# Edge pass, attention-hop kinds: gather-buffer zeroing, gather form and the waits that free the ring slots

A Trainium2 kernel in raw Bass, reviewed for correctness before it was run.

## The reference

~~~python
import numpy as np
import jax
import jax.numpy as jnp
def _softmax(x, axis=-1):
    return jax.nn.softmax(x, axis=axis)
def _gelu(x):
    return jax.nn.gelu(x, approximate=True)
def _silu(x):
    return jax.nn.silu(x)
def _sigmoid(x):
    return jax.nn.sigmoid(x)
def _layernorm(x, axis=-1, eps=1e-05):
    m = jnp.mean(x, axis=axis, keepdims=True)
    v = jnp.var(x, axis=axis, keepdims=True)
    return (x - m) / jnp.sqrt(v + eps)
def _scatter_add(tgt, idx, src, axis=0):
    return tgt.at[idx].add(src)
def _segment_sum(src, seg, n):
    return jax.ops.segment_sum(src, seg, n)
kernel_name = 'mk_gnn_resnorm_d4_gnn_r64_1dfcb5'
def setup_inputs(seed: int=0):
    np.random.seed(seed)
    _w = jnp.asarray
    def _rec_inputs():
        import jax
        import jax.numpy as jnp
        _gk = jax.random.key(seed)
        x = -0.000202 + 1 * jax.random.normal(jax.random.fold_in(_gk, 1), (100000, 64), jnp.float32)
        src = jax.random.randint(jax.random.fold_in(_gk, 2), (50000,), 0, 100000, jnp.int32)
        dst = jax.random.randint(jax.random.fold_in(_gk, 3), (50000,), 0, 100000, jnp.int32)
        _o = jnp.argsort(dst, stable=True)
        src = src[_o]
        dst = dst[_o]
        edge_type_200 = jax.random.randint(jax.random.fold_in(_gk, 12), (50000,), 0, 200, jnp.int32)
        edge_weight = jax.random.uniform(jax.random.fold_in(_gk, 13), (50000,), jnp.float32, 0.0, 1)
        return (x, src, dst, edge_type_200, edge_weight)
    x, src, dst, edge_type_200, edge_weight = _rec_inputs()
    def _L0_gnn_setup():
        import jax, jax.numpy as jnp
        import numpy as np
        N_ENTITIES = 100000
        N_EDGES = 500000
        N_RELATIONS = 200
        DIM = 64
        HEADS = 4
        POW_ITER = 5
        ALPHA = 0.1
        LEAKY_SLOPE = 0.01
        EPS = 1e-16
        def _segment_softmax(scores, seg_ids, num_segments):
            m = jax.ops.segment_max(scores, seg_ids, num_segments=num_segments)
            e = jnp.exp(scores - m[seg_ids])
            denom = jax.ops.segment_sum(e, seg_ids, num_segments=num_segments)
            return e / (denom[seg_ids] + EPS)
        key = jax.random.key(seed)
        ks = jax.random.split(key, 11)
        scale = 0.1
        return {'entity_embed': jax.random.normal(ks[0], (N_ENTITIES, DIM), jnp.float32), 'relation_embed': jax.random.normal(ks[1], (N_RELATIONS, DIM), jnp.float32), 'W_h': jax.random.normal(ks[2], (DIM, HEADS * DIM), jnp.float32) * scale, 'W_t': jax.random.normal(ks[3], (DIM, HEADS * DIM), jnp.float32) * scale, 'W_r': jax.random.normal(ks[4], (DIM, HEADS * DIM), jnp.float32) * scale, 'att_h': jax.random.normal(ks[5], (HEADS, DIM), jnp.float32) * scale, 'att_t': jax.random.normal(ks[6], (HEADS, DIM), jnp.float32) * scale, 'att_r': jax.random.normal(ks[7], (HEADS, DIM), jnp.float32) * scale, 'W_o': jax.random.normal(ks[8], (HEADS * DIM, DIM), jnp.float32) * scale, 'edge_index': jax.random.randint(ks[9], (2, N_EDGES), 0, N_ENTITIES, jnp.int64), 'edge_type': jax.random.randint(ks[10], (N_EDGES,), 0, N_RELATIONS, jnp.int64)}
    _L0_gnn_all = _L0_gnn_setup()
    _L0_gnn_in = {k: v for k, v in _L0_gnn_all.items() if k in ('relation_embed', 'W_h', 'W_t', 'W_r', 'att_h', 'att_t', 'att_r', 'W_o')}
    del _L0_gnn_all
    def _L1_gnn_setup():
        import jax, jax.numpy as jnp
        import numpy as np
        N = 100000
        E = 12500
        D = 64
        NUM_ROUNDS = 4
        EPS = 1e-05
        key = jax.random.key(seed)
        k0, k1, k2 = jax.random.split(key, 3)
        x = jax.random.normal(k0, (N, D), dtype=jnp.float32)
        edge_index = jax.random.randint(k1, (2, E), 0, N, dtype=jnp.int32)
        W = jax.random.normal(k2, (D, D), dtype=jnp.float32) * (1.0 / np.sqrt(D))
        b = jnp.zeros((D,), dtype=jnp.float32)
        gamma = jnp.ones((D,), dtype=jnp.float32)
        beta = jnp.zeros((D,), dtype=jnp.float32)
        return {'x': x, 'edge_index': edge_index, 'W': W, 'b': b, 'gamma': gamma, 'beta': beta, 'num_rounds': NUM_ROUNDS}
    _L1_gnn_all = _L1_gnn_setup()
    _L1_gnn_in = {k: v for k, v in _L1_gnn_all.items() if k in ('W', 'b', 'gamma', 'beta')}
    del _L1_gnn_all
    def _L2_gnn_setup():
        import jax, jax.numpy as jnp
        import numpy as np
        N_NODES = 100000
        N_EDGES_DIR = 12500
        F_IN = 64
        F_OUT = 64
        K = 3
        def _cheb_forward(x, edge_weight, W, bias, edge_index):
            row, col = (edge_index[0], edge_index[1])
            n = x.shape[0]
            deg = jax.ops.segment_sum(edge_weight, row, num_segments=n)
            safe_deg = jnp.where(deg > 0, deg, 1.0)
            dinv = jnp.where(deg > 0, jax.lax.rsqrt(safe_deg), 0.0)
            w = -dinv[row] * edge_weight * dinv[col]
            def prop(t):
                return jax.ops.segment_sum(w[:, None] * t[col], row, num_segments=n)
            Tx0 = x
            out = Tx0 @ W[0]
            Tx1 = prop(Tx0)
            out = out + Tx1 @ W[1]
            for k in range(2, W.shape[0]):
                Tx2 = 2.0 * prop(Tx1) - Tx0
                out = out + Tx2 @ W[k]
                Tx0, Tx1 = (Tx1, Tx2)
            return out + bias
        key = jax.random.key(seed)
        k1, k2, k3, k4, k5 = jax.random.split(key, 5)
        src = jax.random.randint(k1, (N_EDGES_DIR,), 0, N_NODES)
        dst = jax.random.randint(k2, (N_EDGES_DIR,), 0, N_NODES)
        dst = jnp.where(dst == src, (dst + 1) % N_NODES, dst)
        edge_index = jnp.stack([jnp.concatenate([src, dst]), jnp.concatenate([dst, src])])
        edge_weight = jnp.ones((2 * N_EDGES_DIR,), jnp.float32)
        x = jax.random.normal(k3, (N_NODES, F_IN), jnp.float32)
        W = jax.random.normal(k4, (K, F_IN, F_OUT), jnp.float32) * (1.0 / np.sqrt(F_IN * K))
        bias = jax.random.normal(k5, (F_OUT,), jnp.float32) * 0.01
        return {'x': x, 'edge_index': edge_index, 'edge_weight': edge_weight, 'W': W, 'bias': bias}
    _L2_gnn_all = _L2_gnn_setup()
    _L2_gnn_in = {k: v for k, v in _L2_gnn_all.items() if k in ('W', 'bias')}
    del _L2_gnn_all
    def _L3_gnn_setup():
        import jax, jax.numpy as jnp
        import numpy as np
        N = 100000
        E = 25000
        D = 64
        O = 64
        BN_EPS = 1e-05
        key = jax.random.key(seed)
        ks = jax.random.split(key, 8)
        x = jax.random.normal(ks[0], (N, D), dtype=jnp.float32)
        edge_index = jax.random.randint(ks[1], (2, E), 0, N, dtype=jnp.int64)
        s = 1.0 / np.sqrt(D)
        W_lin = jax.random.uniform(ks[2], (D, D), jnp.float32, -s, s)
        b_lin = jax.random.uniform(ks[3], (D,), jnp.float32, -s, s)
        eps = jnp.zeros((1,), jnp.float32)
        W1 = jax.random.uniform(ks[4], (D, D), jnp.float32, -s, s)
        gamma = jnp.ones((D,), jnp.float32)
        beta = jnp.zeros((D,), jnp.float32)
        W2 = jax.random.uniform(ks[5], (O, D), jnp.float32, -s, s)
        return {'x': x, 'edge_index': edge_index, 'W_lin': W_lin, 'b_lin': b_lin, 'eps': eps, 'W1': W1, 'gamma': gamma, 'beta': beta, 'W2': W2}
    _L3_gnn_all = _L3_gnn_setup()
    _L3_gnn_in = {k: v for k, v in _L3_gnn_all.items() if k in ('W_lin', 'b_lin', 'eps', 'W1', 'gamma', 'beta', 'W2')}
    del _L3_gnn_all
    return {'x': x, 'src': src, 'dst': dst, 'edge_type_200': edge_type_200, 'edge_weight': edge_weight, 'L0_gnn_relation_embed': _L0_gnn_in['relation_embed'], 'L0_gnn_W_h': _L0_gnn_in['W_h'], 'L0_gnn_W_t': _L0_gnn_in['W_t'], 'L0_gnn_W_r': _L0_gnn_in['W_r'], 'L0_gnn_att_h': _L0_gnn_in['att_h'], 'L0_gnn_att_t': _L0_gnn_in['att_t'], 'L0_gnn_att_r': _L0_gnn_in['att_r'], 'L0_gnn_W_o': _L0_gnn_in['W_o'], 'L1_gnn_W': _L1_gnn_in['W'], 'L1_gnn_b': _L1_gnn_in['b'], 'L1_gnn_gamma': _L1_gnn_in['gamma'], 'L1_gnn_beta': _L1_gnn_in['beta'], 'L2_gnn_W': _L2_gnn_in['W'], 'L2_gnn_bias': _L2_gnn_in['bias'], 'L3_gnn_W_lin': _L3_gnn_in['W_lin'], 'L3_gnn_b_lin': _L3_gnn_in['b_lin'], 'L3_gnn_eps': _L3_gnn_in['eps'], 'L3_gnn_W1': _L3_gnn_in['W1'], 'L3_gnn_gamma': _L3_gnn_in['gamma'], 'L3_gnn_beta': _L3_gnn_in['beta'], 'L3_gnn_W2': _L3_gnn_in['W2']}
def reference(x, src, dst, edge_type_200, edge_weight, L0_gnn_relation_embed, L0_gnn_W_h, L0_gnn_W_t, L0_gnn_W_r, L0_gnn_att_h, L0_gnn_att_t, L0_gnn_att_r, L0_gnn_W_o, L1_gnn_W, L1_gnn_b, L1_gnn_gamma, L1_gnn_beta, L2_gnn_W, L2_gnn_bias, L3_gnn_W_lin, L3_gnn_b_lin, L3_gnn_eps, L3_gnn_W1, L3_gnn_gamma, L3_gnn_beta, L3_gnn_W2):
    import jax
    import jax.numpy as jnp
    def _L0_gnn_ref(entity_embed, relation_embed, W_h, W_t, W_r, att_h, att_t, att_r, W_o, edge_index, edge_type):
        import jax, jax.numpy as jnp
        import numpy as np
        N_ENTITIES = 100000
        N_EDGES = 500000
        N_RELATIONS = 200
        DIM = 64
        HEADS = 4
        POW_ITER = 5
        ALPHA = 0.1
        LEAKY_SLOPE = 0.01
        EPS = 1e-16
        def _segment_softmax(scores, seg_ids, num_segments):
            m = jax.ops.segment_max(scores, seg_ids, num_segments=num_segments)
            e = jnp.exp(scores - m[seg_ids])
            denom = jax.ops.segment_sum(e, seg_ids, num_segments=num_segments)
            return e / (denom[seg_ids] + EPS)
        head_ids, tail_ids = (edge_index[0], edge_index[1])
        Wh = (entity_embed[head_ids] @ W_h).reshape(-1, HEADS, DIM)
        Wt = (entity_embed[tail_ids] @ W_t).reshape(-1, HEADS, DIM)
        Wr = (relation_embed[edge_type] @ W_r).reshape(-1, HEADS, DIM)
        s_h = jnp.sum(jnp.tanh(Wh) * att_h[None], axis=-1)
        s_t = jnp.sum(jnp.tanh(Wt) * att_t[None], axis=-1)
        s_r = jnp.sum(jnp.tanh(Wr) * att_r[None], axis=-1)
        scores = jax.nn.leaky_relu(s_h + s_t + s_r, negative_slope=LEAKY_SLOPE)
        att = _segment_softmax(scores, head_ids, N_ENTITIES)
        A = (1.0 - ALPHA) * att
        Z0 = entity_embed[:, None, :]
        Z_init = jnp.broadcast_to(Z0, (N_ENTITIES, HEADS, DIM))
        def step(Z, _):
            msgs = A[:, :, None] * Z[tail_ids]
            Z_new = jax.ops.segment_sum(msgs, head_ids, num_segments=N_ENTITIES) + ALPHA * Z0
            return (Z_new, None)
        Z, _ = jax.lax.scan(step, Z_init, None, length=POW_ITER)
        out = Z.reshape(N_ENTITIES, HEADS * DIM) @ W_o
        return out
    def _L1_gnn_ref(x, edge_index, W, b, gamma, beta, num_rounds):
        import jax, jax.numpy as jnp
        import numpy as np
        N = 100000
        E = 12500
        D = 64
        NUM_ROUNDS = 4
        EPS = 1e-05
        n = x.shape[0]
        loops = jnp.arange(n, dtype=edge_index.dtype)
        src = jnp.concatenate([edge_index[0], loops])
        dst = jnp.concatenate([edge_index[1], loops])
        deg = jax.ops.segment_sum(jnp.ones_like(dst, dtype=x.dtype), dst, num_segments=n)
        dis = jnp.where(deg > 0, jax.lax.rsqrt(deg), 0.0)
        norm = dis[src] * dis[dst]
        for _ in range(num_rounds):
            h = x @ W
            msgs = h[src] * norm[:, None]
            agg = jax.ops.segment_sum(msgs, dst, num_segments=n) + b
            mu = agg.mean(axis=-1, keepdims=True)
            var = agg.var(axis=-1, keepdims=True)
            x = (agg - mu) * jax.lax.rsqrt(var + EPS) * gamma + beta
        return x
    def _L2_gnn_ref(x, edge_index, edge_weight, W, bias):
        import jax, jax.numpy as jnp
        import numpy as np
        N_NODES = 100000
        N_EDGES_DIR = 12500
        F_IN = 64
        F_OUT = 64
        K = 3
        def _cheb_forward(x, edge_weight, W, bias, edge_index):
            row, col = (edge_index[0], edge_index[1])
            n = x.shape[0]
            deg = jax.ops.segment_sum(edge_weight, row, num_segments=n)
            safe_deg = jnp.where(deg > 0, deg, 1.0)
            dinv = jnp.where(deg > 0, jax.lax.rsqrt(safe_deg), 0.0)
            w = -dinv[row] * edge_weight * dinv[col]
            def prop(t):
                return jax.ops.segment_sum(w[:, None] * t[col], row, num_segments=n)
            Tx0 = x
            out = Tx0 @ W[0]
            Tx1 = prop(Tx0)
            out = out + Tx1 @ W[1]
            for k in range(2, W.shape[0]):
                Tx2 = 2.0 * prop(Tx1) - Tx0
                out = out + Tx2 @ W[k]
                Tx0, Tx1 = (Tx1, Tx2)
            return out + bias
        return _cheb_forward(x, edge_weight, W, bias, edge_index)
    def _L3_gnn_ref(x, edge_index, W_lin, b_lin, eps, W1, gamma, beta, W2):
        import jax, jax.numpy as jnp
        import numpy as np
        N = 100000
        E = 25000
        D = 64
        O = 64
        BN_EPS = 1e-05
        dst, src = (edge_index[0], edge_index[1])
        h = x @ W_lin.T + b_lin
        message = jax.nn.relu(h[src])
        aggregate = jax.ops.segment_sum(message, dst, num_segments=x.shape[0])
        z = x * (1.0 + eps) + aggregate
        z1 = z @ W1.T
        mean = jnp.mean(z1, axis=0)
        var = jnp.mean((z1 - mean) ** 2, axis=0)
        zn = (z1 - mean) * jax.lax.rsqrt(var + BN_EPS) * gamma + beta
        out = jax.nn.relu(zn) @ W2.T
        return out
    edge_index = jnp.stack([src, dst])
    x = _layernorm(x + _L0_gnn_ref(x, L0_gnn_relation_embed, L0_gnn_W_h, L0_gnn_W_t, L0_gnn_W_r, L0_gnn_att_h, L0_gnn_att_t, L0_gnn_att_r, L0_gnn_W_o, edge_index, edge_type_200), axis=-1)
    x = _layernorm(x + _L1_gnn_ref(x, edge_index, L1_gnn_W, L1_gnn_b, L1_gnn_gamma, L1_gnn_beta, 4), axis=-1)
    x = _layernorm(x + _L2_gnn_ref(x, edge_index, edge_weight, L2_gnn_W, L2_gnn_bias), axis=-1)
    x = _layernorm(x + _L3_gnn_ref(x, edge_index, L3_gnn_W_lin, L3_gnn_b_lin, L3_gnn_eps, L3_gnn_W1, L3_gnn_gamma, L3_gnn_beta, L3_gnn_W2), axis=-1)
    return x
_drawn_inputs = setup_inputs
def setup_inputs(seed=0):
    import zlib
    import numpy as np
    out = dict(_drawn_inputs(seed))
    spreads = {'L1_gnn_b': (0.0, 0.1),
     'L1_gnn_gamma': (1.0, 0.2),
     'L1_gnn_beta': (0.0, 0.1),
     'L3_gnn_gamma': (1.0, 0.2),
     'L3_gnn_beta': (0.0, 0.272)}
    factors = {'L0_gnn_relation_embed': 3.984,
     'L0_gnn_W_h': 6.226,
     'L0_gnn_W_t': 3.755,
     'L0_gnn_W_r': 3.719,
     'L0_gnn_att_h': 6.692,
     'L0_gnn_att_t': 3.852,
     'L0_gnn_att_r': 3.701,
     'L2_gnn_bias': 8.0,
     'L3_gnn_b_lin': 4.049}
    for name, (base, spread) in spreads.items():
        noise = np.random.default_rng([zlib.crc32(name.encode()), seed]).standard_normal(out[name].shape)
        drawn = base * np.exp(spread * noise) if base else spread * noise
        out[name] = jnp.asarray(drawn.astype(out[name].dtype))
    for name, factor in factors.items():
        out[name] = (out[name] * factor).astype(out[name].dtype)
    return out
~~~

## The kernel before

This version passed the check below.

Parts that the change does not touch are left out, as marked.

~~~python
from contextlib import ExitStack, contextmanager
import concourse.bass as bass
from concourse import mybir
P = 128
N = 100000
E = 50000
D = 64
H = 4
R = 200
BLK = 256
NBLK = 392
NP = BLK * NBLK
J = NP // P
TILES = 392
EP = TILES * P
CT = 7
SPAN = 512
HALF = EP // 2
HCOL = TILES // 2
MID = 50176
HSIZE = 1 << 15
FAR = 29 * 256
CH = CT * P
PAIRS = TILES // (2 * CT)
RING = 4
ROUNDS = TILES // (RING * CT)
Q = 98
BIG = float(1 << 20)
NONE = float(EP)
ALU = mybir.AluOpType
ACT = mybir.ActivationFunctionType
AX = mybir.AxisListType
# ... lines 33 to 69 left out
SPENT = []
@contextmanager
def semaphore(nc, name):
    handle = nc.alloc_semaphore(name=name)
# ... lines 74 to 81 left out
def lasting_tensors(nc, ctx, t, w):
    t.ident = ctx.enter_context(nc.sbuf_tensor("ident", [P, P], F32))
    t.ones = ctx.enter_context(nc.sbuf_tensor("ones", [P, P], F32))
    t.bn = ctx.enter_context(nc.sbuf_tensor("bn", [P, 2], F32))
    weight_tensors(nc, ctx, t, w)
def tensors(nc, ctx, t):
    def sb(name, shape, dt=F32):
        return ctx.enter_context(nc.sbuf_tensor(name, shape, dt))
    def dram(name, shape, dt=F32):
        return nc.dram_tensor(name, shape, dt).ap()
# ... lines 92 to 100 left out
    t.got_s, t.got_t = (ctx.enter_context(semaphore(nc, n)) for n in ("got_s", "got_t"))
# ... lines 102 to 105 left out
def constants(nc, t):
    with ExitStack() as ctx:
        diff = ctx.enter_context(nc.sbuf_tensor("diff", [P, BLK], I32))
        row = ctx.enter_context(nc.sbuf_tensor("row", [P, NBLK], I32))
        made = ctx.enter_context(semaphore(nc, "iotas_made"))
# ... lines 111 to 127 left out
def histogram(nc, t, w, lo, hi):
    B, TURN = CT, TILES // (2 * CT)
    with ExitStack() as ctx:
        def sb(name, shape, dt=F32):
            return ctx.enter_context(nc.sbuf_tensor(name, shape, dt))
        def sem(name):
            return ctx.enter_context(semaphore(nc, name))
# ... lines 135 to 140 left out
        ps = ctx.enter_context(nc.psum_tensor("hist_ps", [P, 8, 512], F32))
        XC = 28
# ... lines 143 to 150 left out
        block = ctx.enter_context(nc.Block())
        def part(table, m):
            return table.rearrange("(p j) w -> p j w", p=P)[:, m * (J // XC):(m + 1) * (J // XC), :]
        @block.gpsimd
# ... lines 155 to 157 left out
        def _(dve):
            nc.vector.memset(zeros[:], 0.0).then_inc(zero, 1)
            clear(dve)
            c = Chain(dve, chain)
# ... lines 162 to 193 left out
        def _(pe_):
# ... lines 195 to 199 left out
            for k in range(2):
# ... lines 201 to 215 left out
                nc.tensor.matmul(ps[:, 7, 0:NBLK], t.ones[:], cnt[:, k, 0, :], start=True, stop=False)
                nc.tensor.matmul(ps[:, 7, 0:NBLK], t.beforef[:], cnt[:, k, 1, :], start=False, stop=True).then_inc(pe, 1)
                for a, source in enumerate((node[:, 0],) if k == 0 else (cnt[:, 1], node[:, 1])):
                    for g in range(4):
# ... lines 220 to 226 left out
        def _(act):
            act.wait_ge(ends_in, 16)
            for m in range(XC):
# ... lines 230 to 232 left out
                nc.scalar.copy(wide[:, m % 2, :, D], ends[:, m * (J // XC):(m + 1) * (J // XC)])
                nc.scalar.copy(wide[:, m % 2, :, 0:D], narrow[:, m % 2]).then_inc(x_wide, 1)
                act.wait_ge(x_wide, m + 1)
                act.dma_start(part(t.xe, m), wide[:, m % 2]).then_inc(x_out[m % 2], 16)
# ... lines 237 to 255 left out
UNDER_SCORES = 27
UNDER_SCAN = 11
UNDER_HOP = 250
EARLY = 330
TURNS = 7
def payload_rows(nc, t, rows, k, columns, done):
    for n in columns:
        nc.gpsimd.indirect_dma_start(out=rows[:, n, :], out_offset=None, in_=t.pay,
                                     in_offset=bass.IndirectOffsetOnAxis(t.place[:, k, n:n + 1], 0)).then_inc(done, 16)
def make_keys(nc, t, key, w, lo, hi, y, flip, arrays):
    with ExitStack() as ctx:
        def sb(name, shape, dt=F32):
            return ctx.enter_context(nc.sbuf_tensor(f"mk_{name}", shape, dt))
        def sem(name):
            return ctx.enter_context(semaphore(nc, f"mk_{name}"))
# ... lines 271 to 317 left out
def order_keys(nc, t, key, w, y, z, flip, raw):
    with ExitStack() as ctx:
        def sb(name, shape, dt=F32):
            return ctx.enter_context(nc.sbuf_tensor(f"ok_{name}", shape, dt))
        def sem(name):
            return ctx.enter_context(semaphore(nc, f"ok_{name}"))
# ... lines 324 to 326 left out
        across = ctx.enter_context(nc.psum_tensor("ok_across", [P, 1024], F32))
        along = ctx.enter_context(nc.psum_tensor("ok_along", [P, 1024], F32))
# ... lines 329 to 346 left out
        def _(dve):
            nc.vector.memset(blank[:], 0.0).then_inc(blank_made, 1)
            nc.vector.memset(raw[:], -3.0e38).then_inc(low, 1)
            c = Chain(dve, chain)
# ... lines 351 to 380 left out
        def _(act):
# ... lines 382 to 390 left out
            for tab in (t.edges_a, t.edges_b, t.cheb_rows):
                act.dma_start(tab[EP:EP + P, :], blank[:, 0:tab.shape[1]]).then_inc(cleared, 16)
                clears += 1
            for tab in (t.sum0, t.x3a[NP:NP + 512, :]):
                rows = tab.rearrange("(p r) w -> p (r w)", p=P)
                for a in range(0, rows.shape[1], blank.shape[1]):
                    b = min(rows.shape[1], a + blank.shape[1])
                    act.dma_start(rows[:, a:b], blank[:, 0:b - a]).then_inc(cleared, 16)
                    clears += 1
            act.wait_ge(cleared, 16 * clears)
# ... lines 401 to 416 left out
def read_keys(nc, t, raw):
    with ExitStack() as ctx:
        size = ctx.enter_context(nc.sbuf_tensor("rk_size", [P, 2, TILES + 2], F32))
        top = ctx.enter_context(nc.sbuf_tensor("rk_top", [P, 2, TILES + 2], I32))
        node = ctx.enter_context(nc.sbuf_tensor("rk_node", [P, 3, 2, TILES + 2], F32))
        chain = ctx.enter_context(semaphore(nc, "rk_chain"))
# ... lines 423 to 445 left out
def sort_edges(nc, t, w):
    with ExitStack() as ctx2:
        def sb(name, shape, dt=F32):
            return ctx2.enter_context(nc.sbuf_tensor(name, shape, dt))
        lo, hi = sb("digit_lo", [P, 2, TILES]), sb("digit_hi", [P, 2, TILES])
        with ExitStack() as c2:
            key = c2.enter_context(nc.sbuf_tensor("keys_i", [P, 3, TILES], I32))
            wt = c2.enter_context(nc.sbuf_tensor("weights_in", [P, TILES], F32))
            y, z = (c2.enter_context(nc.sbuf_tensor(n, [P, 2, SPAN], F32)) for n in ("sort_a", "sort_b"))
            raw = c2.enter_context(nc.sbuf_tensor("sorted_raw", [P, 2, TILES + 2], F32))
            flip = c2.enter_context(nc.sbuf_tensor("sort_flip", [P, TURNS + 1], F32))
# ... lines 457 to 460 left out
def add_tensors(nc, ctx, t):
    def sb(name, shape, dt=F32):
        return ctx.enter_context(nc.sbuf_tensor(name, shape, dt))
    def dram(name, shape, dt=F32):
        return nc.dram_tensor(name, shape, dt).ap()
# ... lines 466 to 495 left out
def segment_scan(nc, t, name, factor, adds, outs, reverse, biggest=False, under=None):
    C = len(adds)
# ... lines 498 to 502 left out
    with ExitStack() as ctx:
        ends = ctx.enter_context(nc.sbuf_tensor(f"{name}_ends", [P, 2, C], F32))
        across = ctx.enter_context(nc.sbuf_tensor(f"{name}_across", [C, 4, P], F32))
        into = ctx.enter_context(nc.sbuf_tensor(f"{name}_into", [P, C], F32))
        whole = ctx.enter_context(nc.sbuf_tensor(f"{name}_whole", [P, 1], F32))
        ps = ctx.enter_context(nc.psum_tensor(f"{name}_ps", [P, 3, 512], F32))
        chain = ctx.enter_context(semaphore(nc, f"{name}_chain"))
        turned = ctx.enter_context(semaphore(nc, f"{name}_turned"))
# ... lines 511 to 545 left out
def to_tiles(nc, t, name, rows, outs):
    F = len(rows)
    with ExitStack() as ctx:
        flat = ctx.enter_context(nc.sbuf_tensor(f"{name}_flat", [Q, F, 4, P], F32))
        ps = ctx.enter_context(nc.psum_tensor(f"{name}_ps", [P, 2, 512], F32))
        loaded = ctx.enter_context(semaphore(nc, f"{name}_loaded"))
        turned = ctx.enter_context(semaphore(nc, f"{name}_turned"))
        read = ctx.enter_context(semaphore(nc, f"{name}_read"))
# ... lines 554 to 572 left out
def edge_fields(nc, t):
    with ExitStack() as ctx:
        def sb(name, shape, dt=F32):
            return ctx.enter_context(nc.sbuf_tensor(name, shape, dt))
# ... lines 577 to 590 left out
        with ExitStack() as c2:
            ps = c2.enter_context(nc.psum_tensor("field_ps", [P, 3, 512], F32))
            chain = c2.enter_context(semaphore(nc, "field_chain"))
            stored = c2.enter_context(semaphore(nc, "fields_stored"))
            types_ok = c2.enter_context(semaphore(nc, "types_ok"))
            firsts_ok = c2.enter_context(semaphore(nc, "firsts_ok"))
            turned = c2.enter_context(semaphore(nc, "firsts_turned"))
            types_turned = c2.enter_context(semaphore(nc, "types_turned"))
            types_kept = c2.enter_context(semaphore(nc, "types_kept"))
            made = c2.enter_context(semaphore(nc, "row_made"))
# ... lines 601 to 671 left out
    with ExitStack() as ctx:
        tmp = ctx.enter_context(nc.sbuf_tensor("dinv_tmp", [P, 2, TILES], F32))
        chain = ctx.enter_context(semaphore(nc, "dinv_chain"))
        root = ctx.enter_context(semaphore(nc, "dinv_root"))
# ... lines 676 to 700 left out
def weight_tensors(nc, ctx, t, w):
    def sb(name, shape, dt=F32):
        return ctx.enter_context(nc.sbuf_tensor(name, shape, dt))
# ... lines 704 to 722 left out
def weights(nc, c2, t, w, ps):
    def tmp(name, shape):
        return c2.enter_context(nc.sbuf_tensor(name, shape, F32))
    def sem(name):
        return c2.enter_context(semaphore(nc, name))
# ... lines 728 to 827 left out
def edge_scores(nc, t, x):
    with ExitStack() as ctx:
        def sb(name, shape, dt=F32):
            return ctx.enter_context(nc.sbuf_tensor("sc_" + name, shape, dt))
        def sem(name):
            return ctx.enter_context(semaphore(nc, "sc_" + name))
# ... lines 834 to 844 left out
        psx = ctx.enter_context(nc.psum_tensor("sc_psx", [P, 2, 512], F32))
        psz = ctx.enter_context(nc.psum_tensor("sc_psz", [P, 2, 2, 512], F32))
        pss = ctx.enter_context(nc.psum_tensor("sc_pss", [P, 2, 512], F32))
# ... lines 848 to 856 left out
        def _(pool):
            nc.gpsimd.iota(relid_i[:], [[R // 2, 2]], base=0, channel_multiplier=1).then_inc(ids, 1)
            for n in range(2 * PAIRS):
# ... lines 860 to 863 left out
                for c in range(CT):
                    at = slice(n * CT + c, n * CT + c + 1)
                    for rows, by, cols in ((x, t.s_col, slice(0, D)), (t.xe, t.t_col, slice(D, 2 * D + 1))):
                        pool.indirect_dma_start(out=got[:, u, c, cols], out_offset=None, in_=rows,
                                                in_offset=bass.IndirectOffsetOnAxis(by[:, at], 0)).then_inc(gathered[u], 16)
            payload_rows(nc, t, t.raw, 1, range(UNDER_SCORES), t.got_t)
        @block.sync
        def _(sp):
            @skewed(sp, PAIRS, 2)
            def _(ago):
# ... lines 874 to 878 left out
                for i, u in ago(0):
                    sp.wait_ge(gathered[u], (i + 1) * 32 * CT)
                    sp.sem_inc(sp_passed, 1)
                    sp.dma_start(t.x_dst[bass.ds(i * 2 + u, 1)].rearrange("o p (c d) -> p (o c) d", c=CT),
# ... lines 883 to 908 left out
        def _(dve):
# ... lines 910 to 913 left out
            def _(ago):
                for i, u in ago(0):
                    dve.wait_ge(gathered[u], (i + 1) * 32 * CT)
                    dve.wait_ge(turned[u], i + 1)
                    wait(dve, summed[u], i)
# ... lines 919 to 932 left out
        def _(pe):
            @skewed(pe, PAIRS, 1)
            def _(ago):
                for i, u in ago(0):
                    pe.wait_ge(gathered[u], (i + 1) * 32 * CT)
                    wait(pe, xt_ready[1 - u], i + u)
                    for c in range(CT):
# ... lines 940 to 975 left out
def edge_softmax(nc, t):
    with ExitStack() as ctx:
        def sb(name, shape, dt=F32):
            return ctx.enter_context(nc.sbuf_tensor("sm_" + name, shape, dt))
# ... lines 980 to 1001 left out
        with ExitStack() as c2:
            ready = c2.enter_context(semaphore(nc, "sm_ready"))
# ... lines 1004 to 1017 left out
        with ExitStack() as c2:
            chain = c2.enter_context(semaphore(nc, "sm_chain"))
# ... lines 1020 to 1026 left out
def edge_pass(nc, t, name, kind, runs, span, fix, table=None, idx=None, put=None, target=None):
    heads = kind in ("heads", "heads_out")
    W = H * D if heads else D
    G = table.shape[1] if table is not None else 0
    O = target.shape[1]
    beside = D if kind == "gin" else 0
    turned = kind in ("heads_out", "cheb2")
    C = {"heads_out": 2, "cheb2": 1}.get(kind, 0)
    M = C * P if turned else W
# ... lines 1036 to 1040 left out
    with ExitStack() as ctx:
        def sb(n, shape, dt=F32):
            return ctx.enter_context(nc.sbuf_tensor(f"{name}_{n}", shape, dt))
        def sem(n):
            return ctx.enter_context(semaphore(nc, f"{name}_{n}"))
        def sems(n):
            return [sem(n + str(u)) for u in range(RING)]
        def psum(n, shape):
            return ctx.enter_context(nc.psum_tensor(f"{name}_{n}", shape, F32))
# ... lines 1050 to 1056 left out
        runs_now = sb("runs_now", [P, 2, CT])
        if table is not None:
            got = sb("got", [P, RING, CT, G])
        if heads and table is not None:
            zeros = sb("zeros", [P, CT, G])
        if side is not None:
            sides = sb("side", [P, 2, CT, D])
        if turned:
# ... lines 1065 to 1074 left out
        side_in, product, out_ready = sems("side_in"), sems("product"), sems("out_ready")
        stored, msg_kept, own_in = sems("stored"), sems("msg_kept"), sems("own_in")
        linked, blank, added = sem("linked"), sem("blank"), sem("added")
        runs_ready, side_scaled, zeroed = sems("runs_ready"), sems("side_scaled"), sems("zeroed")
        rt_done, rt_read, gt_done, gt_read, lin_done = sem("rt_done"), sem("rt_read"), sem("gt_done"), sem("gt_read"), sem("lin_done")
        into_summed, into_ready, into_added = sem("into_summed"), sem("into_ready"), sem("into_added")
        sp_passed, pe_passed, setup = sem("sp_passed"), sem("pe_passed"), sem("setup")
# ... lines 1082 to 1098 left out
        def _(pool):
            def gather(n):
                i, u = n // RING, n % RING
                if heads:
                    pool.wait_ge(zeroed[u], i + 1)
                elif kind == "gin":
                    wait(pool, gt_done, n + 1 - RING)
                elif own_msg:
                    wait(pool, msg_ready[u], i)
                else:
                    wait(pool, linked, (n + 1 - RING) * CT)
                for c in range(CT):
                    at = bass.IndirectOffsetOnAxis(idx[:, n * CT + c:n * CT + c + 1], 0)
                    if heads:
                        pool.indirect_dma_start(out=got[:, u, c, :], out_offset=None, in_=table, in_offset=at,
                                                bounds_check=EP - 1, oob_is_err=False).then_inc(gathered[u], 16)
                    else:
                        pool.indirect_dma_start(out=got[:, u, c, :], out_offset=None, in_=table, in_offset=at
                                                ).then_inc(gathered[u], 16)
            def scatter(n):
                i, u = n // RING, n % RING
                pool.wait_ge(*finished(i, u))
                if beside:
                    pool.wait_ge(own_in[u], (i + 1) * 16)
                for c in range(CT):
                    pool.indirect_dma_start(out=target, out_offset=bass.IndirectOffsetOnAxis(put[:, n * CT + c:n * CT + c + 1], 0),
                                            in_=out[:, u % 2, c, :], in_offset=None, bounds_check=NP - 1,
                                            oob_is_err=False).then_inc(stored[u], 16)
            if table is None:
                payload_rows(nc, t, t.raw, 1, range(UNDER_SCORES + 4 * UNDER_SCAN, UNDER_HOP), t.got_t)
# ... lines 1129 to 1138 left out
            pool.indirect_dma_start(out=target, out_offset=bass.IndirectOffsetOnAxis(fix[:, 0:1], 0),
                                    in_=add[:], in_offset=None, compute_op=ALU.add).then_inc(into_added, 16)
            pool.wait_ge(into_added, 16)
        @block.sync
        def _(sp):
            if side is not None or not nodes or beside:
                @staged(sp, ROUNDS, RING, 1)
                def _(ago):
# ... lines 1147 to 1159 left out
                    if not nodes:
                        for i, u in ago(1):
                            at = bass.ds(order(i, u) * CT, CT)
                            sp.wait_ge(*finished(i, u))
                            sp.sem_inc(sp_passed, 1)
                            sp.dma_start(target[0:EP, :].rearrange("(p j) w -> p j w", p=P)[:, at, :], out[:, u % 2]).then_inc(stored[u], 16)
        @block.vector
        def _(dve):
            if kind == "gin":
                nc.vector.memset(gt[:], 1.0)
                nc.vector.tensor_copy(lin[0:D, :], t.lin[:]).then_inc(setup, 1)
                dve.wait_ge(setup, 17)
            if heads and table is not None:
                nc.vector.memset(zeros[:], 0.0)
            nc.vector.memset(acc[:, 1, CT - 1, 0:M], 0.0).then_inc(blank, 1)
            dve.wait_ge(blank, 1)
            @staged(dve, ROUNDS, RING, late)
            def _(ago):
                for i, u in ago(0):
                    at = bass.ds(order(i, u) * CT, CT)
                    if table is not None:
                        dve.wait_ge(gathered[u], (i + 1) * 16 * CT)
                    if side is not None and not banks:
                        dve.wait_ge(side_in[u], (i + 1) * 16)
                    if heads:
# ... lines 1185 to 1190 left out
                        elif banks:
                            g = got[:, u].rearrange("p c (h d) -> p c h d", h=H)
                            m = ps_m[:, 0:CT * W].rearrange("p (c h d) -> p c h d", c=CT, h=H)
                            scaled = ps_side[:, u % 2, 0:CT * D].rearrange("p (c d) -> p c d", c=CT)
                            dve.wait_ge(side_scaled[u], i + 1)
                            wait(dve, linked, order(i, u) * CT)
                            nc.vector.tensor_tensor(m, four(scaled), g, ALU.add).then_inc(added, 1)
                            dve.wait_ge(added, order(i, u) + 1)
                            nc.vector.tensor_tensor(m, m, att, ALU.mult).then_inc(msg_ready[u], 1)
                        else:
                            def head(a, h):
                                return a[:, :, h * D:(h + 1) * D]
                            for h in range(H):
                                ins = nc.vector.scalar_tensor_tensor(head(msg[:, u % 2], h), sides[:, u % 2], 0.1, head(got[:, u], h),
                                                                     ALU.mult, ALU.add)
                            ins.then_inc(added, 1)
                            dve.wait_ge(added, order(i, u) + 1)
                            for h in range(H):
                                ins = nc.vector.scalar_tensor_tensor(head(msg[:, u % 2], h), head(msg[:, u % 2], h), 1.0,
# ... lines 1210 to 1212 left out
                    if kind == "cheb1":
                        past(dve, msg_kept, i, u, 2, 16)
                        nc.vector.tensor_tensor(scale[:, u % 2], got[:, u, :, D], t.w_col[:, at], ALU.mult).then_inc(added, 1)
                        dve.wait_ge(added, order(i, u) + 1)
                        nc.vector.scalar_tensor_tensor(msg[:, u % 2], got[:, u, :, 0:D], 1.0, scale[:, u % 2].unsqueeze(2).to_broadcast([P, CT, D]),
                                                       ALU.mult, ALU.mult).then_inc(msg_ready[u], 1)
# ... lines 1219 to 1235 left out
                    if own_msg:
                        dve.wait_ge(msg_ready[u], i + 1)
                    dve.wait_ge(runs_ready[u], i + 1)
                    terms = ps_m[:, 0:CT * W].rearrange("p (c w) -> p c w", c=CT) if banks else (msg[:, u % 2] if own_msg else got[:, u])
                    for c in range(CT):
# ... lines 1241 to 1261 left out
            WI = D if kind in ("heads_out", "gin") else O
            if O > WI:
                nc.vector.memset(add[:], 0.0).then_inc(blank, 1)
                dve.wait_ge(blank, 2)
            dve.wait_ge(into_summed, 1)
            nc.vector.tensor_copy(add[:, beside:beside + WI], ps_into[:, 0:WI]).then_inc(into_ready, 1)
        @block.scalar
        def _(act):
            if kind == "gin":
                act.dma_start(lin[D:D + 1, :], t.b_lin).then_inc(setup, 16)
            if heads and table is not None:
                act.wait_ge(blank, 1)
                for u in range(RING):
                    nc.scalar.copy(got[:, u], zeros[:]).then_inc(zeroed[u], 1)
            @repeat(act, ROUNDS)
            def _(i):
                for u in range(RING):
                    at = bass.ds(order(i, u) * CT, CT)
                    wait(act, *msg_used(i, u))
                    nc.scalar.copy(runs_now[:, u % 2], runs[:, at]).then_inc(runs_ready[u], 1)
                    if banks:
                        act.wait_ge(side_in[u], (i + 1) * 16)
                        wait(act, added, order(i, u) - 1)
                        nc.scalar.activation(ps_side[:, u % 2, 0:CT * D], sides[:, u % 2].rearrange("p c d -> p (c d)"), ACT.Identity,
                                             scale=0.1).then_inc(side_scaled[u], 1)
                    if heads and table is not None:
                        act.wait_ge(added, order(i, u) + 1)
                        nc.scalar.copy(got[:, u], zeros[:]).then_inc(zeroed[u], 1)
                    if kind == "cheb1":
                        act.wait_ge(msg_ready[u], i + 1)
                        act.dma_start(t.cheb_msg[bass.ds(order(i, u), 1)].rearrange("o p e -> p (o e)"),
# ... lines 1293 to 1309 left out
        def _(pe):
            if kind == "gin":
                pe.wait_ge(setup, 17)
            if kind == "gin" or turned:
                @repeat(pe, ROUNDS)
                def _(i):
                    for u in range(RING):
                        if kind == "gin":
                            pe.wait_ge(gathered[u], (i + 1) * 16 * CT)
                            wait(pe, gt_read, order(i, u))
                            pe.sem_inc(pe_passed, 1)
# ... lines 1321 to 1346 left out
            WI = D if kind in ("heads_out", "gin") else O
# ... lines 1348 to 1358 left out
T = 14
TD = T * D
STEPS = J // (2 * T)
KEPT = 22
EPS = 1e-5
def chunk(table, i, u, width=D):
    return table[0:NP, :].rearrange("(p j) w -> p j w", p=P)[:, bass.ds((i * 2 + u) * T, T), 0:width]
def per_node(col):
# ... lines 1367 to 1369 left out
def dense_pass(nc, t, name, kind, src, add, weight, outs, bias=None, x1=None):
    gathered_in = kind in ("round", "join")
    with ExitStack() as ctx:
        def sb(n, shape, dt=F32):
            return ctx.enter_context(nc.sbuf_tensor(f"{name}_{n}", shape, dt))
        def sems(n):
            return [ctx.enter_context(semaphore(nc, f"{name}_{n}{u}")) for u in range(2)]
        A = add.shape[1]
# ... lines 1378 to 1387 left out
        if bias is not None:
# ... lines 1389 to 1391 left out
            bias_chain = ctx.enter_context(semaphore(nc, f"{name}_bias_chain"))
        banks = 1 if kind == "join" else 2
        ps_t = ctx.enter_context(nc.psum_tensor(f"{name}_ps_t", [P, banks, 1024], F32))
        ps_v = ctx.enter_context(nc.psum_tensor(f"{name}_ps_v", [P, banks, 1024], F32))
# ... lines 1396 to 1401 left out
        if kind == "join":
# ... lines 1403 to 1408 left out
            ps_g = ctx.enter_context(nc.psum_tensor(f"{name}_ps_g", [P, 2, 1024], F32))
            in2_ok, r_ready, g_product = sems("in2_ok"), sems("r_ready"), sems("g_product")
            folded = ctx.enter_context(semaphore(nc, f"{name}_folded"))
            rsq_ready, r_summed, r_var, r_root, r_inv = (sems("rsq_ready"), sems("r_summed"), sems("r_var"), sems("r_root"),
                                                         sems("r_inv"))
        bias_turned, bias_ok = (ctx.enter_context(semaphore(nc, f"{name}_{n}")) for n in ("bias_turned", "bias_ok"))
        sp_passed = ctx.enter_context(semaphore(nc, f"{name}_sp_passed"))
        block = ctx.enter_context(nc.Block())
        TURN, PROD, NORM, SHIFT, JOIN = (2, 3, 4, 5, 6) if gathered_in else (1, 2, 3, 4, None)
        deep = {"first": 5, "cheb": 5, "round": 7, "join": 9}[kind]
        @block.sync
        def _(sp):
            @skewed(sp, STEPS, deep)
            def _(ago):
                for i, u in ago(0):
                    if gathered_in:
                        wait(sp, added[u], i)
                    else:
                        wait(sp, turned[u], i)
# ... lines 1428 to 1457 left out
        def _(pool):
# ... lines 1459 to 1464 left out
            def _(ago):
# ... lines 1466 to 1473 left out
                if gathered_in:
# ... lines 1475 to 1478 left out
                    for i, u in ago(0):
                        pool.wait_ge(in0_ok[u], (i + 1) * 16)
                        pool.wait_ge(in1_ok[u], (i + 1) * 16)
                        wait(pool, turned[u], i)
                        nc.gpsimd.tensor_tensor(g[:, u], in0[:, u], in1[:, u], ALU.add).then_inc(added[u], 1)
        @block.vector
        def _(dve):
# ... lines 1486 to 1519 left out
            def _(ago):
# ... lines 1521 to 1531 left out
                if gathered_in:
                    for i, u in ago(1):
                        dve.wait_ge(added[u], i + 1)
                        nc.vector.tensor_tensor(g[:, u], g[:, u], per_node(t.dis[:, bass.ds((i * 2 + u) * T, T)]),
                                                ALU.mult).then_inc(g_ready[u], 1)
# ... lines 1537 to 1641 left out
        def _(act):
            @skewed(act, STEPS, JOIN if kind == "join" else NORM)
            def _(ago):
# ... lines 1645 to 1651 left out
                for i, u in ago(TURN):
                    act.wait_ge(turned[u], i + 1)
                    wait(act, (g_product if kind == "join" else product)[u], i)
                    nc.scalar.copy(gt[:, u], ps_t[:, u % banks, 0:TD]).then_inc(gt_ready[u], 1)
                for i, u in ago(PROD):
                    if gathered_in:
# ... lines 1658 to 1669 left out
def node_degrees(nc, t):
    with ExitStack() as c2:
        tmp = c2.enter_context(nc.sbuf_tensor("deg_tmp", [P, 4, J], F32))
        index = c2.enter_context(nc.sbuf_tensor("deg_index", [P, J], I32))
        loaded = c2.enter_context(semaphore(nc, "deg_loaded"))
        chain = c2.enter_context(semaphore(nc, "deg_chain"))
        root = c2.enter_context(semaphore(nc, "deg_root"))
# ... lines 1677 to 1703 left out
def gin_first(nc, t, x3a, z1t, kept):
    with ExitStack() as ctx:
        def sb(n, shape, dt=F32):
            return ctx.enter_context(nc.sbuf_tensor(f"bn_{n}", shape, dt))
        def sem(n):
            return ctx.enter_context(semaphore(nc, f"bn_{n}"))
# ... lines 1710 to 1715 left out
        ps_t = ctx.enter_context(nc.psum_tensor("bn_ps_t", [P, 2, 1024], F32))
        ps_z = ctx.enter_context(nc.psum_tensor("bn_ps_z", [P, 2, 1024], F32))
# ... lines 1718 to 1773 left out
        def _(act):
            def step(i, stays):
                for u in range(2):
                    act.wait_ge(turned[u], i + 1)
                    wait(act, product[u], i)
                    nc.scalar.copy(gt[:, u], ps_t[:, u, 0:TD]).then_inc(gt_ready[u], 1)
                for u in range(2):
                    c = bass.ds(i * 2 + u, 1)
# ... lines 1782 to 1826 left out
def gin_last(nc, t, x3, z1t, kept, out):
    with ExitStack() as ctx:
        def sb(n, shape, dt=F32):
            return ctx.enter_context(nc.sbuf_tensor(f"last_{n}", shape, dt))
        def sem(n):
            return ctx.enter_context(semaphore(nc, f"last_{n}"))
# ... lines 1833 to 1836 left out
        ps_v = ctx.enter_context(nc.psum_tensor("last_ps_v", [P, 2, 1024], F32))
# ... lines 1838 to 1928 left out
CHUNKS = TILES // T
OWN = D + 3
def round_tensors(nc, ctx, t):
    def sb(name, shape, dt=F32):
        return ctx.enter_context(nc.sbuf_tensor(name, shape, dt))
    def dram(name, shape, dt=F32):
        return nc.dram_tensor(name, shape, dt).ap()
# ... lines 1936 to 1960 left out
def round_weights(nc, t, w):
    with ExitStack() as ctx:
        def sb(n, shape, dt=F32):
            return ctx.enter_context(nc.sbuf_tensor("rw_" + n, shape, dt))
        def sem(n):
            return ctx.enter_context(semaphore(nc, "rw_" + n))
# ... lines 1967 to 1970 left out
        ps = ctx.enter_context(nc.psum_tensor("rw_ps", [P, 2, 512], F32))
# ... lines 1972 to 1979 left out
        def _(sp):
            sp.wait_ge(blank, 1)
            for k in (1, 2, 3):
                sp.dma_start(t.state[k][NP + EP:NP + EP + P, :], t.tail[:, 0:D]).then_inc(padded, 16)
            sp.dma_start(t.x2[NP:NP + P, :], t.tail[:]).then_inc(padded, 16)
            for h in range(2):
# ... lines 1986 to 2005 left out
        def _(dve):
            nc.vector.memset(t.tail[:], 0.0).then_inc(blank, 1)
            nc.vector.memset(t.bt[:], 0.0)
            nc.vector.memset(t.gw[:], 0.0)
# ... lines 2010 to 2044 left out
def round_pass(nc, t, name, first_chunk, chunks, tkind, table, own, nps, nkind, n_in, n_out, t_out):
# ... lines 2046 to 2048 left out
    G = D + 2 if first else D
    CW = D + 1 if first else D
    nb = 1 if joins else 2
    with ExitStack() as ctx:
        def sb(n, shape, dt=F32):
            return ctx.enter_context(nc.sbuf_tensor(f"{name}_{n}", shape, dt))
        def sem(n):
            return ctx.enter_context(semaphore(nc, f"{name}_{n}"))
        def sems(n, count=2):
            return [sem(f"{n}{u}") for u in range(count)]
        def psum(n, shape):
            return ctx.enter_context(nc.psum_tensor(f"{name}_{n}", shape, F32))
# ... lines 2061 to 2101 left out
        TURN, PROD, NORM = (1, 2, 3) if nps else (0, 0, 0)
        JOIN = NORM + 2 if joins and nps else NORM
        SQUARE = JOIN - 1 if nps else JOIN
        DEEP = JOIN + 1 if nps else JOIN
# ... lines 2106 to 2151 left out
        def _(pool):
            idx = t.t_row_s if first else t.comb_src
            def gather(j):
# ... lines 2155 to 2162 left out
                for b in range(2):
# ... lines 2164 to 2168 left out
                    for c in range(b * CT, (b + 1) * CT):
                        pool.indirect_dma_start(out=got[:, n, c - b * CT, :], out_offset=None, in_=table,
                                                in_offset=bass.IndirectOffsetOnAxis(idx[:, at + c:at + c + 1], 0)
                                                ).then_inc(gathered[n], 16)
            def scatter(j):
                i, s, at = j // 2, j % 2, (first_chunk + j) * T
                pool.wait_ge(y_ready[s * (nps + 1) + nps], i + 1)
                for c in range(T):
                    pool.indirect_dma_start(out=t_out, out_offset=bass.IndirectOffsetOnAxis(t.put_t[:, at + c:at + c + 1], 0),
                                            in_=yt[:, s, c, :], in_offset=None, bounds_check=NP - 1,
                                            oob_is_err=False).then_inc(put_done[s], 16)
            for j in range(chunks + 1):
                if j < chunks:
# ... lines 2182 to 2236 left out
        def _(dve):
            def half(i, s, b):
                n = 2 * s + b
                dve.wait_ge(gathered[n], (i + 1) * 16 * CT)
                if b == 0:
                    dve.wait_ge(runs_ready[s], i + 1)
                    wait(dve, g_ready[s], i)
                for c in range(CT):
# ... lines 2245 to 2409 left out
        def _(act):
            def fetch(i, s):
                base = (first_chunk + i * 2 + s) * T
                if not isinstance(i, int) or i > 0:
                    act.wait_ge(linked, (i * 4 + 2 * s - 2) * CT)
                nc.scalar.copy(runs_now[:, s], t.runs_t[:, bass.ds(base, T)]).then_inc(runs_ready[s], 1)
            for s in range(2):
                fetch(0, s)
# ... lines 2418 to 2420 left out
            def keep_own(i, u):
                if first and is_t(u):
                    s = sub(u)
                    act.wait_ge(own_ok[s], (i + 1) * 16 * T)
                    wait(act, own_stored[s], i * 16)
                    nc.scalar.copy(keep[:, s, :, 0:D + 2], mine[:, s]).then_inc(own_kept[s], 1)
            def root(i, u):
                k = u % 2
# ... lines 2429 to 2465 left out
def fix_pass(nc, t, name, kind, t_out):
    first, join = kind == "first", kind == "join"
    W = D + 1 if first else D
    which = {"first": 0, "mid": 1, "join": 1}[kind]
    with ExitStack() as ctx:
        def sb(n, shape, dt=F32):
            return ctx.enter_context(nc.sbuf_tensor(f"{name}_{n}", shape, dt))
        def sem(n):
            return ctx.enter_context(semaphore(nc, f"{name}_{n}"))
# ... lines 2475 to 2480 left out
        ps = ctx.enter_context(nc.psum_tensor(f"{name}_ps", [P, 5, 512], F32))
# ... lines 2482 to 2567 left out
def cheb_first(nc, t):
    TURN, PROD, NORM, LAST = 1, 2, 3, 4
    with ExitStack() as ctx:
        def sb(n, shape, dt=F32):
            return ctx.enter_context(nc.sbuf_tensor(f"c1_{n}", shape, dt))
        def sem(n):
            return ctx.enter_context(semaphore(nc, f"c1_{n}"))
# ... lines 2575 to 2584 left out
        ps_t = ctx.enter_context(nc.psum_tensor("c1_ps_t", [P, 2, 1024], F32))
        ps_v = ctx.enter_context(nc.psum_tensor("c1_ps_v", [P, 2, 1024], F32))
# ... lines 2587 to 2767 left out
def cheb_second(nc, t):
    OUT, NORM = 1, 2
    with ExitStack() as ctx:
        def sb(n, shape, dt=F32):
            return ctx.enter_context(nc.sbuf_tensor(f"c2_{n}", shape, dt))
        def sem(n):
            return ctx.enter_context(semaphore(nc, f"c2_{n}"))
# ... lines 2775 to 2782 left out
        ps_rt = ctx.enter_context(nc.psum_tensor("c2_ps_rt", [P, 2, 512], F32))
        ps_o = ctx.enter_context(nc.psum_tensor("c2_ps_o", [P, 2, 512], F32))
# ... lines 2785 to 2926 left out
def cheb_fix(nc, t):
    with ExitStack() as ctx:
        def sb(n, shape, dt=F32):
            return ctx.enter_context(nc.sbuf_tensor(f"cf_{n}", shape, dt))
        def sem(n):
            return ctx.enter_context(semaphore(nc, f"cf_{n}"))
        g, sq, y, stat, into = sb("g", [P, D]), sb("sq", [P, D]), sb("y", [P, D]), sb("stat", [P, 4]), sb("into", [P, 1], I32)
        ps = ctx.enter_context(nc.psum_tensor("cf_ps", [P, 512], F32))
# ... lines 2935 to 2967 left out
def target_rows(nc, t):
    with ExitStack() as ctx:
        mask, part_of = (ctx.enter_context(nc.sbuf_tensor(f"tr_{n}", [P, 2, TILES], F32)) for n in ("choice", "choice_parts"))
        source = ctx.enter_context(nc.sbuf_tensor("tr_source", [P, TILES], F32))
        chain = ctx.enter_context(semaphore(nc, "tr_chain"))
# ... lines 2973 to 2995 left out
def node_tensors(nc, ctx, t):
    def sb(name, shape, dt=F32):
        return ctx.enter_context(nc.sbuf_tensor(name, shape, dt))
    def dram(name, shape, dt=F32):
        return nc.dram_tensor(name, shape, dt).ap()
# ... lines 3001 to 3008 left out
def four_layers(nc, w, out):
    SPENT.clear()
    with ExitStack() as ctx:
# ... lines 3012 to 3038 left out
        kept = ctx.enter_context(nc.sbuf_tensor("z1_kept", [P, 2 * KEPT, TD], F32))
        gin_first(nc, t, t.x3a, t.z1t, kept)
        gin_last(nc, t, t.x3a, t.z1t, kept, out)
def kernel(**inputs):
# ... lines 3043 to 3062 left out
    for name, v in arrays.items():
        w[name] = nc.dram_tensor(f"in_{name}", v.shape, mybir.dt.from_np(v.dtype), kind="ExternalInput").ap()
    out = nc.dram_tensor("out", [NP, D], F32, kind="ExternalOutput").ap()
# ... lines 3066 to 3069 left out
~~~

## The change

The attention hops gather, for each edge, the finished sum row of its tail, and a tail with no outgoing edge must contribute zero. Until now the ScalarEngine zeroed each slot of `got` and the gather skipped out-of-range indices. The new version uses the zero rows kept at the end of the edge tables, so every gather writes its slot in full. This drops the `zeros` tile, the `zeroed` semaphores and the per-chunk ScalarEngine copy, and a slot is refilled as soon as the VectorEngine has read it.

~~~diff
--- before.py
+++ after.py
@@ -1056,10 +1056,8 @@
         scale = sb("scale", [P, 2, CT])
         runs_now = sb("runs_now", [P, 2, CT])
         if table is not None:
             got = sb("got", [P, RING, CT, G])
-        if heads and table is not None:
-            zeros = sb("zeros", [P, CT, G])
         if side is not None:
             sides = sb("side", [P, 2, CT, D])
         if turned:
             rt = sb("rt", [P, C, CH])
@@ -1074,9 +1072,9 @@
         gathered, msg_ready = sems("gathered"), sems("msg_ready")
         side_in, product, out_ready = sems("side_in"), sems("product"), sems("out_ready")
         stored, msg_kept, own_in = sems("stored"), sems("msg_kept"), sems("own_in")
         linked, blank, added = sem("linked"), sem("blank"), sem("added")
-        runs_ready, side_scaled, zeroed = sems("runs_ready"), sems("side_scaled"), sems("zeroed")
+        runs_ready, side_scaled = sems("runs_ready"), sems("side_scaled")
         rt_done, rt_read, gt_done, gt_read, lin_done = sem("rt_done"), sem("rt_read"), sem("gt_done"), sem("gt_read"), sem("lin_done")
         into_summed, into_ready, into_added = sem("into_summed"), sem("into_ready"), sem("into_added")
         sp_passed, pe_passed, setup = sem("sp_passed"), sem("pe_passed"), sem("setup")
         block = ctx.enter_context(nc.Block())
@@ -1099,23 +1097,19 @@
         def _(pool):
             def gather(n):
                 i, u = n // RING, n % RING
                 if heads:
-                    pool.wait_ge(zeroed[u], i + 1)
+                    wait(pool, added, n + 1 - RING)
                 elif kind == "gin":
                     wait(pool, gt_done, n + 1 - RING)
                 elif own_msg:
                     wait(pool, msg_ready[u], i)
                 else:
                     wait(pool, linked, (n + 1 - RING) * CT)
                 for c in range(CT):
                     at = bass.IndirectOffsetOnAxis(idx[:, n * CT + c:n * CT + c + 1], 0)
-                    if heads:
-                        pool.indirect_dma_start(out=got[:, u, c, :], out_offset=None, in_=table, in_offset=at,
-                                                bounds_check=EP - 1, oob_is_err=False).then_inc(gathered[u], 16)
-                    else:
-                        pool.indirect_dma_start(out=got[:, u, c, :], out_offset=None, in_=table, in_offset=at
-                                                ).then_inc(gathered[u], 16)
+                    pool.indirect_dma_start(out=got[:, u, c, :], out_offset=None, in_=table, in_offset=at
+                                            ).then_inc(gathered[u], 16)
             def scatter(n):
                 i, u = n // RING, n % RING
                 pool.wait_ge(*finished(i, u))
                 if beside:
@@ -1168,10 +1162,8 @@
             if kind == "gin":
                 nc.vector.memset(gt[:], 1.0)
                 nc.vector.tensor_copy(lin[0:D, :], t.lin[:]).then_inc(setup, 1)
                 dve.wait_ge(setup, 17)
-            if heads and table is not None:
-                nc.vector.memset(zeros[:], 0.0)
             nc.vector.memset(acc[:, 1, CT - 1, 0:M], 0.0).then_inc(blank, 1)
             dve.wait_ge(blank, 1)
             @staged(dve, ROUNDS, RING, late)
             def _(ago):
@@ -1268,12 +1260,8 @@
         @block.scalar
         def _(act):
             if kind == "gin":
                 act.dma_start(lin[D:D + 1, :], t.b_lin).then_inc(setup, 16)
-            if heads and table is not None:
-                act.wait_ge(blank, 1)
-                for u in range(RING):
-                    nc.scalar.copy(got[:, u], zeros[:]).then_inc(zeroed[u], 1)
             @repeat(act, ROUNDS)
             def _(i):
                 for u in range(RING):
                     at = bass.ds(order(i, u) * CT, CT)
@@ -1283,11 +1271,8 @@
                         act.wait_ge(side_in[u], (i + 1) * 16)
                         wait(act, added, order(i, u) - 1)
                         nc.scalar.activation(ps_side[:, u % 2, 0:CT * D], sides[:, u % 2].rearrange("p c d -> p (c d)"), ACT.Identity,
                                              scale=0.1).then_inc(side_scaled[u], 1)
-                    if heads and table is not None:
-                        act.wait_ge(added, order(i, u) + 1)
-                        nc.scalar.copy(got[:, u], zeros[:]).then_inc(zeroed[u], 1)
                     if kind == "cheb1":
                         act.wait_ge(msg_ready[u], i + 1)
                         act.dma_start(t.cheb_msg[bass.ds(order(i, u), 1)].rearrange("o p e -> p (o e)"),
                                       msg[:, u % 2].rearrange("p c d -> p (c d)")).then_inc(msg_kept[u], 16)
~~~

## The check

The check is the build for the chip, then a run in the instruction-level simulator with its race detector on. The run must end, and the outputs must be finite and agree with the reference within bounds. The ways it can end:

A. it passes
B. a data race: two accesses to the same memory (SBUF, PSUM or DRAM) that nothing orders, a PSUM bank conflict among them
C. a semaphore race: a wait that different increments can meet, or an increment or clear that is not ordered with a wait and can change what the wait sees
D. deadlock or hang: instructions wait on each other for ever, whether the build finds the cycle, the simulator stops, or the run times out
E. NaN or inf turns up in an output or on the way
F. wrong values: finite, but they differ from the reference by more than the check allows
G. a read of memory that was never written or still holds another tile's data, or an access out of bounds
H. the build refuses the kernel: no space, an operand or instruction that the hardware rules do not allow, or a check of the builder such as low-precision accumulation
I. the chip stops the program with an error

## The review, before the run

**Absent rows: where values could break.** The old gather skipped any index above `EP - 1` and left ScalarE's zeros in place. The new gather reads whatever row the index names.
- `NONE = float(EP)`, so an absent tail should name row 50176.
- That row exists. `order_keys` runs `act.dma_start(tab[EP:EP + P, :], blank[:, 0:tab.shape[1]])` for `t.edges_a`, `t.edges_b` and `t.cheb_rows`, over the full width, and then waits on `cleared`.
- The per-chunk store goes to `target[0:EP, :]`, so it never touches the tail rows.

The code that fills `idx` is not shown. If absent tails or the 176 padding edges carried `BIG` (1048576), the read would fall outside the table's EP + P rows. Against that, the non-heads kinds already gather without a bounds check. `cheb_rows` gets the same zero tail, presumably for the same index.

**Carry fix into the same table.** The accumulate through `fix[:, 0:1]` also writes `target` and has no bounds check. If idle partitions were sent to row EP with a non-zero `add`, the zero row would be spoiled for the next hop. `add` comes from `ps_into`, apparently a product with `span`, which should be zero where no run crosses. Partition 0 has nothing before it. `cheb_rows` appears to be under the same exposure and passed.

**Slot reuse of `got`.** Chunk n uses slot n % 4, so its previous user is chunk n-4. The new line is `wait(pool, added, n + 1 - RING)`, which means `added >= n-3`, so chunk n-4 has incremented.
- With a table, each chunk increments `added` once.
- In the `banks` branch the increment is on the only instruction that reads `got`; the following multiply reads `m` and `att`.
- In the other branch it is on the last of four head operations, all in VectorE order. The removed ScalarE overwrite relied on the same increment.
- For n = 0 to 3 the value is at most 0. The helper already receives such values from `wait(pool, gt_done, n + 1 - RING)`.

**`gathered[u]`.** Seven DMAs of 16 give 112 per round, and VectorE waits for `(i + 1) * 16 * CT`. The next round on that slot is issued only after `added`, which follows that wait. Two rounds therefore cannot mix in one count.

**First write of `got`.** Every column of every slot is now written by DMA before VectorE reads it, and no row is skipped. The prefill is not needed as initialisation.

**Ordering that ScalarE lost.** It no longer waits for `added >= n+1` in each chunk, so it can run further ahead.
- `ps_side[:, u % 2]` is still guarded by `wait(act, added, order(i, u) - 1)`, so chunk n-2 has been read.
- Each half uses 448 fp32 of what looks like a 512-wide bank. The write for n+1 and the VectorE read for n then fall in different banks, which the Trainium skill's PSUM page permits.
- `runs_now[:, u % 2]` is guarded by `wait(act, *msg_used(i, u))`, whose definition is not shown. The first heads pass and the other kinds never had the removed wait and use this guard with the same two buffers.

**Deadlock.** The Pool wait replaces a stricter one, because `zeroed` came after the same `added` count. ScalarE lost waits and gained none. No new cycle appears.

**Leftovers.** `zeroed` and `zeros` vanish from every visible use. The remaining `blank` waits are on VectorE and still match its two memsets. SBUF use falls by 7 × 256 × 4 = 7168 bytes per partition.

**DRAM.** The gather reads `table` while the pass writes `target`; the hops appear to alternate `edges_a` and `edges_b`. The preceding pass ends with `pool.wait_ge(into_added, 16)`.

**Numerics.** A gathered zero row gives the same arithmetic as a prefilled zero.

The least trusted place is the pairing of `idx` with rows from EP upward: every absent index must land in the zero rows, and the carry fix must leave them at zero. The visible constants and clears support both.

Chances: A 77%, B 6%, C 2%, D 2%, E 1%, F 6%, G 5%, H 1%, I 0%.

Forecast: A

## The result

The version passed the check. It also gave the right result on a Trainium2 chip.

## Which parts matter

Each of these was run through the same check:

- the change without its part at lines 1078 to 1078 (from `runs_ready, side_scaled, zeroed = sems("runs_ready"), sems("side_scale`) of the kernel before: passed the check
- the change without its part at lines 1112 to 1117 (from `if heads:`) of the kernel before: produced NaN or inf ("NonfiniteError: dt.float32@first_v_set:[[1792, 128], [1, 896]]_acted has 320 nonfinite elements, 0.27901785714285715%")

## Why

**The absent rows decide it.** The old gather skipped indices above `EP - 1` and relied on ScalarE having put zeros in `got`. The new code removes both the zeros and the skip.

EP is 392 × 128 = 50176 and `NONE = float(EP)`, so an absent row is meant to name row 50176. That row exists and is set to zero beforehand. `order_keys` runs `act.dma_start(tab[EP:EP + P, :], blank[:, 0:tab.shape[1]])` over the full width and later waits for `cleared`. The pass's per-chunk store to an edge table covers only `target[0:EP, :]`.

The run that kept the old gather branch at lines 1112 to 1117 shows that the two removals belong together. There the bounds check still skipped rows while nothing zeroed `got`, and the check ended with `320 nonfinite elements` in `first_v_set:[[1792, 128], [1, 896]]_acted`. Indices beyond `EP - 1` therefore do occur, and a skipped row needs something else to fill it. A skipped row of a fresh slot would keep whatever was left at those bytes, in this kernel likely an earlier phase's data. A skipped row in a slot used before would keep whatever was last there: an earlier chunk's row, finite but wrong, if one was written at that place. In the version as written every gather writes its whole row, so neither can happen.

**Reuse of a `got` slot.** Chunk n shares its slot with chunk n-4. In program order Pool reaches `wait(pool, added, n + 1 - RING)` before it issues chunk n, and waits for `added >= n-3`. VectorE increments `added` once per chunk, on its last read of `got` in both visible branches. Count n-3 therefore covers chunks 0 to n-4.

A looser `n - RING` would ask only for chunk n-5, and the DMA could overwrite rows still being read. A wait of `n + 1` would hang: Pool would stop before gather n for an increment that VectorE makes only after `gathered[u]` of chunk n. Neither slip was run.

**`gathered[u]`.** Each round adds 7 × 16 = 112, matching `(i + 1) * 16 * CT`. The next round on that slot starts only after `added`, which VectorE raises after passing this wait, so two rounds cannot fill one count.

**ScalarE running further ahead.** It lost its per-chunk wait for `added` to reach n+1. In the `banks` branch `ps_side[:, u % 2]` keeps `wait(act, added, order(i, u) - 1)`, so chunk n-2 has been read before its half is rewritten. `runs_now` keeps `wait(act, *msg_used(i, u))`. The whole version passed with the race detector on.

**The semaphore list.** Leaving `zeroed` allocated at line 1078 also passed, so that line is only cleanup.

**Not settled.** No run varied the new Pool wait alone. No run shows which of the rows from EP upward the absent indices name. No run isolates the accumulate through `fix`. The pass shows only that, together, these gave right values on the tested input.

## On a chip

The version also gave the right result on a Trainium2 chip, so the values are confirmed there for that run. ScalarE now runs less tightly behind VectorE, and the Trainium skill's PSUM page says that two engines in one bank and quadrant at once raise an error instead of being arbitrated. One good run does not cover every timing; that ordering rests on the waits in the code and on the race detector's pass.

## The review in hindsight

The forecast was right. The step that decided it was tying `NONE = float(EP)` to a row that exists, is cleared at full width, and is not overwritten by `target[0:EP, :]`. The statement that every slot is written in full before VectorE reads it was equally needed. The run that kept the bounds check confirms it from the other side, since that run produced nonfinite elements.

The slot count, `added >= n-3` for chunk n-4, was worked out with numbers and agrees with the pass.

One weakness is real. The bounds of `idx` and the row that idle partitions of `fix` name were closed partly by analogy with `cheb_rows` and the non-heads kinds. The review marked this pairing as its least trusted place, which was fair. The runs support it as a whole without isolating it.

## What to carry to other kernels

When a prefill that covered skipped gather rows is removed, check that the skip is removed with it and that every index now names a row that exists, with those once skipped naming a row that holds the neutral value. Dropping the prefill while keeping the bounds check gave nonfinite elements here. Where the prefill also freed the buffer slot, recount the wait that replaces it: for a ring of R slots, chunk n needs the reader's count to cover chunk n - R. For each engine that lost a wait, find the guard that still protects each buffer it writes.
